# Language, expert and profile conditioned token layers with low-rank adapters and normalization

A Trainium2 kernel in raw Bass, and a series of changes to it. Each change is traced through the code, then its result is given.

The kernel handles 128 rows of 64 tokens in 16 blocks of 8 rows, and `steps` runs a software pipeline in which one step does the front of block n + 1, the main part of block n and the tail of block n - 1. TensorE multiplies float32 values split into a high and a low float32r part, ScalarE makes the high parts, and DVE and Pool make the low parts, the masks and the additions. The tail gathers per-row weights through ids loaded into registers and ends in a normalization with `bn_stats`, `bn_aggr` and a power of -0.5 on Pool. SP loads inputs and per-row vectors and stores the results. Named semaphores order all of this, with thresholds computed from the block number.

## The inputs

The reference program's inputs, by name, type and shape:

~~~text
x: float32 [128, 64, 256]
itok_B_0_3: int32 [128]
itok_B_0_7: int32 [128]
itok_B_0_6: int32 [128]
L0_cond_lora_A: float32 [4, 16, 256]
L0_cond_lora_B: float32 [4, 256, 16]
L0_cond_lang_embed: float32 [4, 256]
L1_cond_wi: float32 [1024, 256]
L1_cond_wo: float32 [256, 1024]
L1_cond_common_wi_a: float32 [16, 256]
L1_cond_common_wi_b: float32 [1024, 16]
L1_cond_common_wo_a: float32 [16, 1024]
L1_cond_common_wo_b: float32 [256, 16]
L1_cond_experts_wi_a: float32 [8, 16, 256]
L1_cond_experts_wi_b: float32 [8, 1024, 16]
L1_cond_experts_wo_a: float32 [8, 16, 1024]
L1_cond_experts_wo_b: float32 [8, 256, 16]
L2_cond_weight: float32 [8, 256, 256]
L2_cond_bias: float32 [8, 256]
L3_cond_down_w: float32 [8, 256, 128]
L3_cond_down_b: float32 [8, 128]
L3_cond_up_w: float32 [8, 128, 256]
L3_cond_up_b: float32 [8, 256]
L3_cond_ln_g: float32 [8, 256]
L3_cond_ln_b: float32 [8, 256]
~~~

## The kernel

This version passes the check below.

~~~python
from contextlib import ExitStack
import concourse.bass as bass
from concourse import mybir
F32 = mybir.dt.float32
F32R = mybir.dt.float32r
I32 = mybir.dt.int32
ALU = mybir.AluOpType
ACT = mybir.ActivationFunctionType
P = 128
ROWS, SEQ, D = 128, 64, 256
TOKENS = ROWS * SEQ
KD = D // P
F = 1024
KF = F // P
RANK, LANGS, EXPERTS, PROFILES = 16, 4, 8, 8
BOTTLE = 128
ALPHA = 2.0
EPS = 1e-5
BR = 8
BT = BR * SEQ
BLOCKS = ROWS // BR
HR = BR // 2
HT = HR * SEQ
PAIRS = HR // 2
ADDS = 2 * D + BOTTLE
CHUNK = 1024
def build(nc, xT, lang, expert, profile, lang_emb, common_wi_a, common_wi_bT, common_wo_a, common_wo_bT,
          weights, sub_b, prof_adds, prof_g, out):
    ctx = ExitStack()
    with ctx:
        def sb(name, shape, dt=F32):
            return ctx.enter_context(nc.sbuf_tensor(name, shape, dt))
        def sem(name):
            return ctx.enter_context(nc.semaphore(name))
        w_small = sb("w_small", [P, 2, CHUNK], F32R)
        w_ewib = sb("w_ewib", [P, 2, F], F32R)
        w_wi = sb("w_wi", [P, 2, KD * F], F32R)
        w_ewoa = sb("w_ewoa", [P, 2, KF * P], F32R)
        w_wo = sb("w_wo", [P, 2, KF * D], F32R)
        w_sub = sb("w_sub", [P, 2, KD * EXPERTS * D], F32R)
        w_down = sb("w_down", [P, 2, KD * PROFILES * BOTTLE], F32R)
        w_up = sb("w_up", [P, 2, PROFILES * D], F32R)
        w_la = w_small[:, :, 0:2 * P].rearrange("p s (k m) -> p s k m", k=KD)
        w_lb = w_small[:, :, 256:512]
        w_ewia = w_small[:, :, 512:768].rearrange("p s (k m) -> p s k m", k=KD)
        w_ewob = w_small[:, :, 768:1024]
        ids = sb("ids", [1, 2 * ROWS], I32)
        id_bc = sb("id_bc", [P, 2, ROWS], I32)
        id_f = sb("id_f", [P, 2, ROWS])
        group_i = sb("group_i", [P, 4], I32)
        group = sb("group", [P, 4])
        mask = sb("mask", [P, 2, ROWS])
        hot = sb("hot", [LANGS, ROWS])
        emb = sb("emb", [LANGS, D])
        emb_cols = sb("emb_cols", [P, KD, ROWS])
        ident = sb("ident", [P, P])
        x_in = sb("x_in", [P, KD, BT])
        x1 = sb("x1", [P, 2, KD, BT])
        x1p = sb("x1p", [P, 2, 2, KD, BT], F32R)
        tf = sb("tf", [P, BT])
        t2f = sb("t2f", [P, BT])
        t0p = sb("t0p", [P, BT], F32R)
        t1p = sb("t1p", [P, 2, BT], F32R)
        t2p = sb("t2p", [P, 2, BT], F32R)
        hp = sb("hp", [P, 2, 2, BT], F32R)
        xpad = sb("xpad", [P, 2, KD, HR * P], F32R)
        zpad = sb("zpad", [P, 2, HR * P], F32R)
        x3 = sb("x3", [P, 2, PAIRS * D])
        y = sb("y", [P, 2, PAIRS * D])
        z = sb("z", [P, PAIRS * BOTTLE])
        sub_bias = sb("sub_bias", [P, PAIRS, D])
        adds = sb("adds", [P, PAIRS, ADDS])
        gains = sb("gains", [P, PAIRS, D])
        stats = sb("stats", [P, PAIRS, 6])
        mv = sb("mv", [P, 2, PAIRS, 2])
        rstd = sb("rstd", [P, 2, PAIRS])
        minus_half = sb("minus_half", [P, PAIRS])
        eps = sb("eps", [P, PAIRS])
        stage = x1[:, :, :, :].rearrange("p s k t -> p s (k t)")
        ca_i, cb_i = t2f[0:RANK, 0:D], y[0:RANK, :, :].rearrange("r s f -> r (s f)")
        ca_o, cb_o = x3[0:RANK, :, :].rearrange("r s f -> r (s f)"), tf[0:RANK, 0:D]
        banks = [ctx.enter_context(nc.psum_tensor(f"bank{i}", [P, 512], F32)) for i in range(8)]
        h_bank = banks[0:2]
        x2_bank = banks[2:4]
        t2_bank = banks[4]
        x3_bank = [banks[5], banks[7]]
        x3t_bank = [banks[6], banks[5]]
        z_bank = [banks[7], banks[7]]
        zt_bank = [banks[5], banks[5]]
        y_bank = [banks[6], banks[5]]
        t0_bank = banks[6]
        x1_bank = [banks[6], banks[7]]
        t1_bank = banks[6]
        ids_landed = sem("ids_landed")
        tables_landed = sem("tables_landed")
        common_landed = sem("common_landed")
        stage_landed = [sem("stage0_landed"), sem("stage1_landed")]
        chunk_split = sem("chunk_split")
        consts_made = sem("consts_made")
        ident_made = sem("ident_made")
        setup_v = sem("setup_v")
        masks_made = sem("masks_made")
        emb_psum = sem("emb_psum")
        emb_made = sem("emb_made")
        common_psum = sem("common_psum")
        common_added = sem("common_added")
        chunk_hi = sem("chunk_hi")
        x_landed, xh_ready, xl_ready, xe_ready = sem("x_landed"), sem("xh_ready"), sem("xl_ready"), sem("xe_ready")
        t0_psum, t0_masked, t0_hi, t0_lo = sem("t0_psum"), sem("t0_masked"), sem("t0_hi"), sem("t0_lo")
        x1_psum, x1_full, x1_hi, x1_lo = sem("x1_psum"), sem("x1_full"), sem("x1_hi"), sem("x1_lo")
        t1_psum, t1_masked, t1_hi, t1_lo = sem("t1_psum"), sem("t1_masked"), sem("t1_hi"), sem("t1_lo")
        h_psum, h_hi, h_lo, h_used = sem("h_psum"), sem("h_hi"), sem("h_lo"), sem("h_used")
        t2_psum, t2_masked, t2_hi, t2_lo = sem("t2_psum"), sem("t2_masked"), sem("t2_hi"), sem("t2_lo")
        x2_psum, x2_full, x2_hi, x2_lo = sem("x2_psum"), sem("x2_full"), sem("x2_hi"), sem("x2_lo")
        x3_psum, x3_rows = sem("x3_psum"), sem("x3_rows")
        x3t_psum, x3t_hi, x3t_lo = sem("x3t_psum"), sem("x3t_hi"), sem("x3t_lo")
        z_psum, z_rows = sem("z_psum"), sem("z_rows")
        zt_psum, zt_hi, zt_lo = sem("zt_psum"), sem("zt_hi"), sem("zt_lo")
        y_base, x3_base = sem("y_base"), sem("x3_base")
        y_psum, y_rows, y_stats, y_moments = sem("y_psum"), sem("y_rows"), sem("y_stats"), sem("y_moments")
        var_eps, y_rstd, y_norm, y_gained, out_rows = sem("var_eps"), sem("y_rstd"), sem("y_norm"), sem("y_gained"), sem("out_rows")
        bias_landed, adds_landed, gains_landed = sem("bias_landed"), sem("adds_landed"), sem("gains_landed")
        out_stored = [sem("out0_stored"), sem("out1_stored")]
        block = ctx.enter_context(nc.Block())
        N_CHUNKS = weights.shape[0]
        CHUNKS = ([(w_small, 0)] + [(w_ewib, 0)] + [(w_wi, CHUNK * k) for k in range(KD)] + [(w_ewoa, 0)]
                  + [(w_wo, CHUNK * c) for c in range(2)] + [(w_sub, CHUNK * c) for c in range(4)]
                  + [(w_down, CHUNK * c) for c in range(2)] + [(w_up, CHUNK * c) for c in range(2)])
        assert len(CHUNKS) == N_CHUNKS
        WI_CHUNKS, WO_CHUNKS, SUB_CHUNKS = (2, 3), (5, 6), (7, 8, 9, 10)
        def f32(ap):
            return ap.bitcast(F32)
        def rows_of(v):
            return v.rearrange("p k (r c) -> p k r c", c=SEQ)
        def pad_x(part):
            return xpad[:, part, :, :].rearrange("p k (r c) -> p k r c", c=P)[:, :, :, 0:SEQ]
        def pad_z(part):
            return zpad[:, part, :].rearrange("p (r c) -> p r c", c=P)[:, :, 0:SEQ]
        def first_block(n):
            return isinstance(n, int) and n == 0
        def steps(eng, step):
            step(-1, 1, False, False, True)
            step(0, 0, True, False, True)
            step(1, 1, True, True, True)
            with eng.Fori(1, BLOCKS // 2 - 1) as i:
                step(2 * i, 0, True, True, True)
                step(2 * i + 1, 1, True, True, True)
            step(BLOCKS - 2, 0, True, True, True)
            step(BLOCKS - 1, 1, True, True, False)
            step(BLOCKS, 0, False, True, False)
        @block.sync
        def _(sp):
            sp.dma_start(ids[0:1, 0:ROWS], expert).then_inc(ids_landed, 16)
            sp.dma_start(ids[0:1, ROWS:2 * ROWS], profile).then_inc(ids_landed, 16)
            sp.dma_start(stage[:, 0, :], weights[0]).then_inc(stage_landed[0], 16)
            sp.dma_start(id_bc[:, 0, :], lang.partition_broadcast(P)).then_inc(tables_landed, 16)
            sp.dma_start(id_bc[:, 1, :], expert.partition_broadcast(P)).then_inc(tables_landed, 16)
            sp.dma_start(emb[:, :], lang_emb).then_inc(tables_landed, 16)
            sp.dma_start(stage[:, 1, :], weights[1]).then_inc(stage_landed[1], 16)
            sp.dma_start(ca_i, common_wi_a).then_inc(common_landed, 16)
            sp.dma_start(cb_i, common_wi_bT).then_inc(common_landed, 16)
            sp.dma_start(ca_o, common_wo_a).then_inc(common_landed, 16)
            sp.dma_start(cb_o, common_wo_bT).then_inc(common_landed, 16)
            for c in range(2, N_CHUNKS):
                sp.wait_ge(chunk_split, c - 1)
                sp.dma_start(stage[:, c % 2, :], weights[c]).then_inc(stage_landed[c % 2], 16)
            sp.wait_ge(ids_landed, 32)
            def row_ids(base, row0):
                return [sp.value_load(ids[0:1, bass.ds(base + row0 + r, 1)], min_val=0, max_val=EXPERTS - 1)
                        for r in range(HR)]
            def step(n, par, main, tail, front):
                blk_t, blk_f = n - 1, n + 1
                if front:
                    if main:
                        sp.wait_ge(x1_full, 2 * blk_f)
                    sp.dma_start(x_in[:, :, :], xT[:, :, bass.ds(blk_f * BT, BT)]).then_inc(x_landed, 16)
                if tail:
                    for half in range(2):
                        done = 2 * blk_t + half
                        row0 = blk_t * BR + half * HR
                        es = row_ids(0, row0)
                        sp.wait_ge(x3_rows, done)
                        for r in range(HR):
                            q = slice((r % 2) * SEQ, (r % 2) * SEQ + SEQ)
                            sp.dma_start(sub_bias[q, r // 2, :],
                                         sub_b[bass.ds(es[r], 1), :].rearrange("a c -> (a c)").partition_broadcast(SEQ)).then_inc(bias_landed, 16)
                        ps = row_ids(ROWS, row0)
                        sp.wait_ge(x3_base, done)
                        sp.wait_ge(z_rows, done)
                        for r in range(HR):
                            q = slice((r % 2) * SEQ, (r % 2) * SEQ + SEQ)
                            sp.dma_start(adds[q, r // 2, :],
                                         prof_adds[bass.ds(ps[r], 1), :].rearrange("a c -> (a c)").partition_broadcast(SEQ)).then_inc(adds_landed, 16)
                        sp.wait_ge(y_gained, done)
                        for r in range(HR):
                            q = slice((r % 2) * SEQ, (r % 2) * SEQ + SEQ)
                            sp.dma_start(gains[q, r // 2, :],
                                         prof_g[bass.ds(ps[r], 1), :].rearrange("a c -> (a c)").partition_broadcast(SEQ)).then_inc(gains_landed, 16)
                        if half == 1:
                            store(blk_t, 0)
                    store(blk_t, 1)
            def store(blk, half):
                sp.wait_ge(out_rows, 2 * blk + half + 1)
                dst = out[bass.ds(blk * BT + half * HT, HT), :].rearrange("(t p) c -> p t c", p=P)
                sp.dma_start(dst, y[:, half, :].rearrange("p (t c) -> p t c", c=D)).then_inc(out_stored[half], 16)
            steps(sp, step)
            sp.wait_ge(out_stored[0], 16 * BLOCKS)
            sp.wait_ge(out_stored[1], 16 * BLOCKS)
        @block.tensor
        def _(pe):
            def mm3(bank, w, x, first, last, skip=False):
                nc.tensor.matmul(bank, w(0), x(0), start=first, stop=False, skip_group_check=skip)
                nc.tensor.matmul(bank, w(1), x(0), start=False, stop=False, skip_group_check=skip)
                return nc.tensor.matmul(bank, w(0), x(1), start=False, stop=last, skip_group_check=skip)
            pe.wait_ge(masks_made, 1)
            for k in range(KD):
                last = nc.tensor.matmul(t2_bank[:, k * ROWS:(k + 1) * ROWS], emb[:, k * P:(k + 1) * P], hot[:, :],
                                        start=True, stop=True)
            last.then_inc(emb_psum, 1)
            pe.wait_ge(common_landed, 64)
            for k in range(KD):
                for j in range(2):
                    last = nc.tensor.matmul(banks[2 * k + j][:, :], ca_i[:, k * P:(k + 1) * P],
                                            cb_i[:, j * 512:(j + 1) * 512], start=True, stop=True)
                last.then_inc(common_psum, 1)
            pe.wait_ge(emb_made, 1)
            for m in range(KF):
                last = nc.tensor.matmul(banks[4 + m // 2][:, (m % 2) * D:(m % 2) * D + D], ca_o[:, m * P:(m + 1) * P],
                                        cb_o, start=True, stop=True)
                if m % 4 == 3:
                    last.then_inc(common_psum, 1)
            pe.wait_ge(ids_landed, 32)
            pe.wait_ge(ident_made, 2)
            pe.wait_ge(consts_made, 2)
            def w_of(t, lo, n=P):
                return lambda part: t[:, part, lo:lo + n]
            def row_ids(base, row0):
                return [pe.value_load(ids[0:1, bass.ds(base + row0 + r, 1)], min_val=0, max_val=EXPERTS - 1)
                        for r in range(HR)]
            def hidden(n, par, m):
                if m >= 2 or not first_block(n):
                    pe.wait_ge(h_lo, 8 * n + m - 1)
                bank = h_bank[m % 2][:, :]
                if m == 0:
                    pe.wait_ge(x1_hi, n + 1)
                    pe.wait_ge(x1_lo, n + 1)
                for k in range(KD):
                    mm3(bank, w_of(w_wi, k * F + m * P), lambda part: x1p[:, par, part, k, :], k == 0, False)
                if m == 0:
                    pe.wait_ge(t1_hi, n + 1)
                    pe.wait_ge(t1_lo, n + 1)
                mm3(bank, w_of(w_ewib, m * P), lambda part: t1p[:, part, :], False, True).then_inc(h_psum, 1)
            def outputs(n, m):
                if m == 0:
                    pe.wait_ge(x2_full, 2 * n)
                    pe.wait_ge(t2_masked, n)
                pe.wait_ge(h_hi, 8 * n + m + 1)
                pe.wait_ge(h_lo, 8 * n + m + 1)
                hid = lambda part: hp[:, m % 2, part, :]
                mm3(t2_bank[:, :], w_of(w_ewoa, m * P), hid, m == 0, m == KF - 1)
                for k in range(KD):
                    last = mm3(x2_bank[k][:, :], w_of(w_wo, m * D + k * P), hid, m == 0, False)
                last.then_inc(h_used, 1)
            def t0(blk, par):
                if not first_block(blk):
                    pe.wait_ge(t1_masked, blk)
                pe.wait_ge(xh_ready, blk + 1)
                pe.wait_ge(xl_ready, blk + 1)
                for k in range(KD):
                    last = mm3(t0_bank[:, :], lambda part: w_la[:, part, k, :],
                               lambda part: x1p[:, par, part, k, :], k == 0, k == KD - 1)
                last.then_inc(t0_psum, 1)
            def x1_cols(blk):
                pe.wait_ge(t0_masked, blk + 1)
                pe.wait_ge(t0_hi, blk + 1)
                pe.wait_ge(t0_lo, blk + 1)
                for k in range(KD):
                    for part in range(2):
                        last = nc.tensor.matmul(x1_bank[k][:, :], w_lb[:, part, k * P:(k + 1) * P], t0p[:, :],
                                                start=part == 0, stop=part == 1)
                    last.then_inc(x1_psum, 1)
            def t1(blk, par):
                pe.wait_ge(x1_full, 2 * blk + 2)
                pe.wait_ge(x1_hi, blk + 1)
                pe.wait_ge(x1_lo, blk + 1)
                for k in range(KD):
                    last = mm3(t1_bank[:, :], lambda part: w_ewia[:, part, k, :],
                               lambda part: x1p[:, par, part, k, :], k == 0, k == KD - 1)
                last.then_inc(t1_psum, 1)
            def x2_cols(blk):
                pe.wait_ge(t2_hi, blk + 1)
                pe.wait_ge(t2_lo, blk + 1)
                for k in range(KD):
                    last = mm3(x2_bank[k][:, :], w_of(w_ewob, k * P), lambda part: t2p[:, part, :], False, True)
                last.then_inc(x2_psum, 1)
            def window(t, r):
                lo = r * P - (r % 2) * SEQ
                return lambda part: t(part)[:, lo:lo + P]
            def x3_of(blk, half):
                es = row_ids(0, blk * BR + half * HR)
                pe.wait_ge(x2_hi, 2 * blk + half + 1)
                pe.wait_ge(x2_lo, 2 * blk + half + 1)
                for r in range(HR):
                    bank = x3_bank[half][:, (r // 2) * D:(r // 2) * D + D]
                    for k in range(KD):
                        last = mm3(bank, window(lambda part: xpad[:, part, k, :], r),
                                   lambda part: w_sub[:, part, bass.ds(es[r] * D + k * EXPERTS * D, D)],
                                   r % 2 == 0 and k == 0, r % 2 == 1 and k == KD - 1)
                last.then_inc(x3_psum, 1)
            def x3t(blk, half):
                pe.wait_ge(x3_rows, 2 * blk + half + 1)
                for k in range(KD):
                    for t in range(PAIRS):
                        last = nc.tensor.transpose(x3t_bank[half][:, k * HT + t * P:k * HT + (t + 1) * P],
                                                   x3[:, half, t * D + k * P:t * D + (k + 1) * P], ident[:, :])
                last.then_inc(x3t_psum, 1)
            def z_of(blk, half):
                ps = row_ids(ROWS, blk * BR + half * HR)
                pe.wait_ge(x3t_hi, 2 * blk + half + 1)
                pe.wait_ge(x3t_lo, 2 * blk + half + 1)
                for r in range(HR):
                    bank = z_bank[half][:, (r // 2) * BOTTLE:(r // 2) * BOTTLE + BOTTLE]
                    for k in range(KD):
                        last = mm3(bank, window(lambda part: xpad[:, part, k, :], r),
                                   lambda part: w_down[:, part, bass.ds(ps[r] * BOTTLE + k * PROFILES * BOTTLE, BOTTLE)],
                                   r % 2 == 0 and k == 0, r % 2 == 1 and k == KD - 1)
                last.then_inc(z_psum, 1)
                return ps
            def zt(blk, half):
                pe.wait_ge(z_rows, 2 * blk + half + 1)
                for t in range(PAIRS):
                    last = nc.tensor.transpose(zt_bank[half][:, t * P:(t + 1) * P],
                                               z[:, t * BOTTLE:(t + 1) * BOTTLE], ident[:, :])
                last.then_inc(zt_psum, 1)
            def y_of(blk, half, ps):
                pe.wait_ge(zt_hi, 2 * blk + half + 1)
                pe.wait_ge(zt_lo, 2 * blk + half + 1)
                for r in range(HR):
                    last = mm3(y_bank[half][:, (r // 2) * D:(r // 2) * D + D],
                               window(lambda part: zpad[:, part, :], r),
                               lambda part: w_up[:, part, bass.ds(ps[r] * D, D)], r % 2 == 0, r % 2 == 1)
                last.then_inc(y_psum, 1)
            def step(n, par, main, tail, front):
                blk_t, blk_f = n - 1, n + 1
                if main:
                    hidden(n, par, 0)
                if tail:
                    outputs(blk_t, KF - 1)
                if main:
                    hidden(n, par, 1)
                if tail:
                    x2_cols(blk_t)
                if main:
                    outputs(n, 0)
                    hidden(n, par, 2)
                if tail:
                    pe.wait_ge(y_rows, 2 * blk_t)
                    x3_of(blk_t, 0)
                if main:
                    outputs(n, 1)
                if tail:
                    if main:
                        pe.wait_ge(t1_masked, n + 1)
                    x3t(blk_t, 0)
                if main:
                    hidden(n, par, 3)
                if tail:
                    if main:
                        pe.wait_ge(x1_full, 2 * n + 2)
                    ps = z_of(blk_t, 0)
                if main:
                    outputs(n, 2)
                if tail:
                    zt(blk_t, 0)
                if main:
                    hidden(n, par, 4)
                if tail:
                    y_of(blk_t, 0, ps)
                    x3_of(blk_t, 1)
                if main:
                    outputs(n, 3)
                if tail:
                    x3t(blk_t, 1)
                if front:
                    if tail:
                        pe.wait_ge(y_rows, 2 * blk_t + 1)
                    t0(blk_f, 1 - par)
                if main:
                    hidden(n, par, 5)
                if tail:
                    ps = z_of(blk_t, 1)
                if main:
                    outputs(n, 4)
                if tail:
                    zt(blk_t, 1)
                if main:
                    hidden(n, par, 6)
                if front:
                    x1_cols(blk_f)
                if tail:
                    y_of(blk_t, 1, ps)
                if main:
                    outputs(n, 5)
                    hidden(n, par, 7)
                if front:
                    t1(blk_f, 1 - par)
                if main:
                    outputs(n, 6)
            pe.wait_ge(chunk_split, N_CHUNKS)
            steps(pe, step)
        @block.scalar
        def _(act):
            def copy(dst, src, scale=1.0):
                return nc.scalar.activation(dst, src, ACT.Copy, scale=scale)
            act.wait_ge(emb_psum, 1)
            copy(emb_cols[:, :, :].rearrange("p k r -> p (k r)"), t2_bank[:, 0:KD * ROWS]).then_inc(emb_made, 1)
            for c, (dst, col) in enumerate(CHUNKS):
                if c in WI_CHUNKS + WO_CHUNKS + SUB_CHUNKS:
                    act.wait_ge(common_added, 1 + (WI_CHUNKS + WO_CHUNKS + SUB_CHUNKS).index(c))
                else:
                    act.wait_ge(stage_landed[c % 2], 16 * (c // 2 + 1))
                if c == 0:
                    copy(dst[:, 0, 0:768], stage[:, 0, 0:768])
                    copy(dst[:, 0, 768:1024], stage[:, 0, 768:1024], ALPHA).then_inc(chunk_hi, 1)
                else:
                    copy(dst[:, 0, col:col + CHUNK], stage[:, c % 2, :], ALPHA if c == 1 else 1.0).then_inc(chunk_hi, 1)
            def step(n, par, main, tail, front):
                blk_t, blk_f = n - 1, n + 1
                def h(m):
                    if m >= 2 or not first_block(n):
                        act.wait_ge(h_used, 8 * n + m - 1)
                    act.wait_ge(h_psum, 8 * n + m + 1)
                    nc.scalar.activation(hp[:, m % 2, 0, :], h_bank[m % 2][:, :], ACT.Relu).then_inc(h_hi, 1)
                def x2(half):
                    act.wait_ge(z_psum, 2 * blk_t + half)
                    act.wait_ge(x2_full, 2 * blk_t + 2)
                    copy(pad_x(0), rows_of(x1[:, 1 - par, :, half * HT:(half + 1) * HT])).then_inc(x2_hi, 1)
                def x3t(half):
                    act.wait_ge(x3t_psum, 2 * blk_t + half + 1)
                    copy(pad_x(0), rows_of(x3t_bank[half][:, :].rearrange("p (k t) -> p k t", k=KD))).then_inc(x3t_hi, 1)
                def zt(half):
                    act.wait_ge(y_psum, 2 * blk_t + half)
                    act.wait_ge(zt_psum, 2 * blk_t + half + 1)
                    nc.scalar.activation(pad_z(0), zt_bank[half][:, 0:HT].rearrange("p (r c) -> p r c", c=SEQ),
                                         ACT.Relu).then_inc(zt_hi, 1)
                if main:
                    h(0)
                if tail:
                    act.wait_ge(x2_psum, blk_t)
                    act.wait_ge(t2_masked, blk_t + 1)
                    copy(t2p[:, 0, :], t2f[:, :]).then_inc(t2_hi, 1)
                if main:
                    h(1)
                if tail:
                    x2(0)
                if front:
                    if main:
                        act.wait_ge(h_psum, 8 * n)
                    act.wait_ge(x_landed, 16 * blk_f + 16)
                    copy(x1p[:, 1 - par, 0, :, :].rearrange("p k t -> p (k t)"),
                         x_in[:, :, :].rearrange("p k t -> p (k t)")).then_inc(xh_ready, 1)
                if main:
                    h(2)
                if tail:
                    x3t(0)
                if main:
                    h(3)
                if tail:
                    x2(1)
                    zt(0)
                if main:
                    h(4)
                if tail:
                    x3t(1)
                if front:
                    if main:
                        act.wait_ge(x1_psum, 2 * blk_f)
                    act.wait_ge(t0_masked, blk_f + 1)
                    copy(t0p[:, :], tf[:, :]).then_inc(t0_hi, 1)
                if main:
                    h(5)
                if tail:
                    zt(1)
                if main:
                    h(6)
                if front:
                    act.wait_ge(x1_full, 2 * blk_f + 2)
                    copy(x1p[:, 1 - par, 0, :, :].rearrange("p k t -> p (k t)"),
                         x1[:, 1 - par, :, :].rearrange("p k t -> p (k t)")).then_inc(x1_hi, 1)
                if main:
                    h(7)
                if front:
                    if main:
                        act.wait_ge(h_psum, 8 * n + 8)
                    act.wait_ge(t1_masked, blk_f + 1)
                    copy(t1p[:, 0, :], tf[:, :]).then_inc(t1_hi, 1)
            steps(act, step)
        @block.vector
        def _(dve):
            V = nc.vector
            dve.wait_ge(consts_made, 1)
            V.memset(f32(xpad[:, :, :, :]), 0.0)
            V.memset(f32(zpad[:, :, :]), 0.0)
            V.memset(eps[:, :], EPS)
            V.memset(minus_half[:, :], -0.5).then_inc(consts_made, 1)
            V.tensor_scalar(group_i[:, 1:2], group_i[:, 2:3], 4, None, ALU.arith_shift_right).then_inc(setup_v, 1)
            dve.wait_ge(setup_v, 1)
            V.tensor_scalar(group_i[:, 0:1], group_i[:, 1:2], 3, None, ALU.bitwise_and).then_inc(setup_v, 1)
            dve.wait_ge(setup_v, 2)
            V.tensor_copy(group[:, 0:3], group_i[:, 0:3]).then_inc(setup_v, 1)
            dve.wait_ge(tables_landed, 48)
            V.tensor_copy(id_f[:, :, :], id_bc[:, :, :]).then_inc(setup_v, 1)
            dve.wait_ge(setup_v, 4)
            V.tensor_scalar(mask[:, 0, :], id_f[:, 0, :], group[:, 0:1], None, ALU.is_equal)
            V.tensor_scalar(mask[:, 1, :], id_f[:, 1, :], group[:, 1:2], None, ALU.is_equal)
            V.tensor_scalar(hot[:, :], id_f[0:LANGS, 0, :], group[0:LANGS, 2:3], None,
                            ALU.is_equal).then_inc(masks_made, 1)
            added = 0
            for c, (dst, col) in enumerate(CHUNKS):
                src = stage[:, c % 2, :]
                if c in WI_CHUNKS + WO_CHUNKS + SUB_CHUNKS:
                    dve.wait_ge(stage_landed[c % 2], 16 * (c // 2 + 1))
                    if c in WI_CHUNKS:
                        k = c - WI_CHUNKS[0]
                        dve.wait_ge(common_psum, k + 1)
                        parts = [banks[2 * k], banks[2 * k + 1]]
                    elif c in WO_CHUNKS:
                        q = c - WO_CHUNKS[0]
                        dve.wait_ge(common_psum, 3 + q)
                        parts = [banks[4 + 2 * q], banks[5 + 2 * q]]
                    if c in SUB_CHUNKS:
                        dve.wait_ge(ident_made, 2)
                        k = (c - SUB_CHUNKS[0]) // 2
                        diag = src.rearrange("p (e o) -> p e o", o=D)[:, :, k * P:(k + 1) * P]
                        last = V.tensor_tensor(diag, diag, ident[:, :].unsqueeze(1).broadcast_to([P, 4, P]), ALU.add)
                    else:
                        for j in range(2):
                            s = src[:, j * 512:(j + 1) * 512]
                            last = V.scalar_tensor_tensor(out=s, in0=parts[j][:, :], scalar=ALPHA, in1=s,
                                                          op0=ALU.mult, op1=ALU.add)
                    last.then_inc(common_added, 1)
                    added += 1
                    dve.wait_ge(common_added, added)
                dve.wait_ge(chunk_hi, c + 1)
                if c == 0:
                    V.tensor_tensor(dst[:, 1, 0:768], src[:, 0:768], f32(dst[:, 0, 0:768]), ALU.subtract)
                    last = V.scalar_tensor_tensor(out=dst[:, 1, 768:1024], in0=src[:, 768:1024], scalar=ALPHA,
                                                  in1=f32(dst[:, 0, 768:1024]), op0=ALU.mult, op1=ALU.subtract)
                else:
                    last = V.scalar_tensor_tensor(out=dst[:, 1, col:col + CHUNK], in0=src,
                                                  scalar=ALPHA if c == 1 else 1.0,
                                                  in1=f32(dst[:, 0, col:col + CHUNK]), op0=ALU.mult, op1=ALU.subtract)
                last.then_inc(chunk_split, 1)
            def step(n, par, main, tail, front):
                blk_t, blk_f = n - 1, n + 1
                def h(m):
                    dve.wait_ge(h_hi, 8 * n + m + 1)
                    if m == 7 and tail:
                        dve.wait_ge(y_stats, 2 * blk_t + 2)
                    V.scalar_tensor_tensor(out=hp[:, m % 2, 1, :], in0=h_bank[m % 2][:, :], scalar=0.0,
                                           in1=f32(hp[:, m % 2, 0, :]), op0=ALU.max, op1=ALU.subtract).then_inc(h_lo, 1)
                def masked(dst, bank, which, blk):
                    m = mask[:, which, bass.ds(blk * BR, BR)].unsqueeze(2).broadcast_to([P, BR, SEQ])
                    return V.tensor_tensor(dst.rearrange("p (r c) -> p r c", c=SEQ),
                                           bank[:, :].rearrange("p (r c) -> p r c", c=SEQ), m, ALU.mult)
                def x3_(half):
                    dve.wait_ge(x3_psum, 2 * blk_t + half + 1)
                    dve.wait_ge(bias_landed, 16 * HR * (2 * blk_t + half + 1))
                    dve.wait_ge(out_rows, 2 * blk_t)
                    V.tensor_tensor(x3[:, half, :], x3_bank[half][:, :],
                                    sub_bias[:, :, :].rearrange("p t c -> p (t c)"), ALU.add).then_inc(x3_rows, 1)
                def x3t(half):
                    dve.wait_ge(x3t_hi, 2 * blk_t + half + 1)
                    if half == 1:
                        dve.wait_ge(y_stats, 2 * blk_t + 1)
                    V.tensor_tensor(pad_x(1), rows_of(x3t_bank[half][:, :].rearrange("p (k t) -> p k t", k=KD)),
                                    f32(pad_x(0)), ALU.subtract).then_inc(x3t_lo, 1)
                def z_(half):
                    dve.wait_ge(z_psum, 2 * blk_t + half + 1)
                    dve.wait_ge(adds_landed, 16 * HR * (2 * blk_t + half + 1))
                    V.tensor_tensor(z[:, :].rearrange("p (t c) -> p t c", c=BOTTLE),
                                    z_bank[half][:, 0:PAIRS * BOTTLE].rearrange("p (t c) -> p t c", c=BOTTLE),
                                    adds[:, :, 2 * D:ADDS], ALU.add).then_inc(z_rows, 1)
                def zt(half):
                    dve.wait_ge(zt_hi, 2 * blk_t + half + 1)
                    V.scalar_tensor_tensor(out=pad_z(1), in0=zt_bank[half][:, 0:HT].rearrange("p (r c) -> p r c", c=SEQ),
                                           scalar=0.0, in1=f32(pad_z(0)), op0=ALU.max, op1=ALU.subtract).then_inc(zt_lo, 1)
                def y_(half):
                    dve.wait_ge(y_psum, 2 * blk_t + half + 1)
                    dve.wait_ge(y_base, 2 * blk_t + half + 1)
                    V.tensor_tensor(y[:, half, :], y_bank[half][:, :], y[:, half, :], ALU.add).then_inc(y_rows, 1)
                def stat(half):
                    dve.wait_ge(y_rows, 2 * blk_t + half + 1)
                    for t in range(PAIRS):
                        last = V.bn_stats(stats[:, t, :], y[:, half, t * D:(t + 1) * D])
                    last.then_inc(y_stats, 1)
                def aggregate(half):
                    if not main:
                        dve.wait_ge(y_stats, 2 * blk_t + half + 1)
                    for t in range(PAIRS):
                        last = V.bn_aggr(mv[:, half, t, :], stats[:, t, :])
                    last.then_inc(y_moments, 1)
                def normalize(half):
                    dve.wait_ge(y_rstd, 2 * blk_t + half + 1)
                    for t in range(PAIRS):
                        v = y[:, half, t * D:(t + 1) * D]
                        last = V.tensor_scalar(v, v, mv[:, half, t, 0:1], rstd[:, half, t:t + 1],
                                               ALU.subtract, ALU.mult)
                    last.then_inc(y_norm, 1)
                if main:
                    h(0)
                if tail:
                    dve.wait_ge(h_used, 8 * blk_t + 8)
                    dve.wait_ge(t2_lo, blk_t)
                    masked(t2f[:, :], t2_bank, 1, blk_t).then_inc(t2_masked, 1)
                if main:
                    h(1)
                if tail:
                    dve.wait_ge(x2_psum, blk_t + 1)
                    for k in range(KD):
                        V.tensor_tensor(x1[:, 1 - par, k, :], x2_bank[k][:, :], x1[:, 1 - par, k, :],
                                        ALU.add).then_inc(x2_full, 1)
                if main:
                    h(2)
                if tail:
                    x3_(0)
                    x3t(0)
                if main:
                    h(3)
                if tail:
                    z_(0)
                    zt(0)
                if main:
                    h(4)
                if tail:
                    y_(0)
                    x3_(1)
                    stat(0)
                    x3t(1)
                    aggregate(0)
                if front:
                    if main:
                        dve.wait_ge(t1_lo, blk_f)
                    dve.wait_ge(t0_psum, blk_f + 1)
                    masked(tf[:, :], t0_bank, 0, blk_f).then_inc(t0_masked, 1)
                if main:
                    h(5)
                if front:
                    dve.wait_ge(t0_hi, blk_f + 1)
                    V.tensor_tensor(t0p[SEQ:P, :], tf[SEQ:P, :], f32(t0p[SEQ:P, :]), ALU.subtract).then_inc(t0_lo, 1)
                if tail:
                    normalize(0)
                    z_(1)
                    zt(1)
                if main:
                    h(6)
                if front:
                    if tail:
                        dve.wait_ge(x2_hi, 2 * blk_t + 2)
                        dve.wait_ge(x2_lo, 2 * blk_t + 2)
                    dve.wait_ge(xe_ready, blk_f + 1)
                    for k in range(KD):
                        dve.wait_ge(x1_psum, 2 * blk_f + k + 1)
                        V.tensor_tensor(x1[:, 1 - par, k, :], x1_bank[k][:, :], x_in[:, k, :],
                                        ALU.add).then_inc(x1_full, 1)
                if tail:
                    y_(1)
                    stat(1)
                if main:
                    h(7)
                if tail:
                    aggregate(1)
                if front:
                    dve.wait_ge(t0_lo, blk_f + 1)
                    dve.wait_ge(t1_psum, blk_f + 1)
                    masked(tf[:, :], t1_bank, 1, blk_f).then_inc(t1_masked, 1)
                if tail:
                    normalize(1)
            dve.wait_ge(chunk_split, N_CHUNKS)
            steps(dve, step)
        @block.gpsimd
        def _(pool):
            G = nc.gpsimd
            G.iota(group_i[:, 2:3], pattern=[[0, 1]], base=0, channel_multiplier=1).then_inc(consts_made, 1)
            G.memset(ident[:, :], 0.0).then_inc(ident_made, 1)
            pool.wait_ge(ident_made, 1)
            G.affine_select(out=ident[:, :], in_=ident[:, :], compare_op=ALU.not_equal, fill=1.0, base=0,
                            pattern=[[-1, P]], channel_multiplier=1).then_inc(ident_made, 1)
            pool.wait_ge(emb_made, 1)
            pool.wait_ge(consts_made, 2)
            def step(n, par, main, tail, front):
                blk_t, blk_f = n - 1, n + 1
                def x2(half):
                    pool.wait_ge(x2_hi, 2 * blk_t + half + 1)
                    G.tensor_tensor(pad_x(1), rows_of(x1[:, 1 - par, :, half * HT:(half + 1) * HT]), f32(pad_x(0)),
                                    ALU.subtract).then_inc(x2_lo, 1)
                def base(half):
                    done = 2 * blk_t + half
                    pool.wait_ge(x3_rows, done + 1)
                    pool.wait_ge(adds_landed, 16 * HR * (done + 1))
                    pool.wait_ge(out_stored[half], 16 * blk_t)
                    x3v = x3[:, half, :].rearrange("p (t c) -> p t c", c=D)
                    G.tensor_tensor(y[:, half, :].rearrange("p (t c) -> p t c", c=D), x3v, adds[:, :, 0:D],
                                    ALU.add).then_inc(y_base, 1)
                    pool.wait_ge(x3t_psum, done + 1)
                    pool.wait_ge(y_base, done + 1)
                    G.tensor_tensor(x3v, x3v, adds[:, :, D:2 * D], ALU.add).then_inc(x3_base, 1)
                def inverse_deviation(half):
                    pool.wait_ge(y_moments, 2 * blk_t + half + 1)
                    G.tensor_tensor(rstd[:, half, :], mv[:, half, :, 1], eps[:, :], ALU.add).then_inc(var_eps, 1)
                    pool.wait_ge(var_eps, 2 * blk_t + half + 1)
                    G.tensor_tensor(rstd[:, half, :], rstd[:, half, :], minus_half[:, :], ALU.pow).then_inc(y_rstd, 1)
                def finish(half):
                    done = 2 * blk_t + half
                    pool.wait_ge(y_norm, done + 1)
                    pool.wait_ge(gains_landed, 16 * HR * (done + 1))
                    G.tensor_tensor(y[:, half, :], y[:, half, :], gains[:, :, :].rearrange("p t c -> p (t c)"),
                                    ALU.mult).then_inc(y_gained, 1)
                    pool.wait_ge(y_gained, done + 1)
                    pool.wait_ge(x3_base, done + 1)
                    G.tensor_tensor(y[:, half, :], y[:, half, :], x3[:, half, :], ALU.add).then_inc(out_rows, 1)
                if tail:
                    pool.wait_ge(t2_hi, blk_t + 1)
                    G.tensor_tensor(t2p[:, 1, :], t2f[:, :], f32(t2p[:, 0, :]), ALU.subtract).then_inc(t2_lo, 1)
                    x2(0)
                if front:
                    pool.wait_ge(xh_ready, blk_f + 1)
                    G.tensor_tensor(x1p[:, 1 - par, 1, :, :].rearrange("p k t -> p (k t)"),
                                    x_in[:, :, :].rearrange("p k t -> p (k t)"),
                                    f32(x1p[:, 1 - par, 0, :, :]).rearrange("p k t -> p (k t)"),
                                    ALU.subtract).then_inc(xl_ready, 1)
                    pool.wait_ge(xl_ready, blk_f + 1)
                    for k in range(KD):
                        e = emb_cols[:, k, bass.ds(blk_f * BR, BR)].unsqueeze(2).broadcast_to([P, BR, SEQ])
                        v = x_in[:, k, :].rearrange("p (r c) -> p r c", c=SEQ)
                        last = G.tensor_tensor(v, v, e, ALU.add)
                    last.then_inc(xe_ready, 1)
                if tail:
                    base(0)
                    x2(1)
                    base(1)
                if tail:
                    inverse_deviation(0)
                    finish(0)
                if front:
                    pool.wait_ge(x1_hi, blk_f + 1)
                    G.tensor_tensor(x1p[:, 1 - par, 1, :, :].rearrange("p k t -> p (k t)"),
                                    x1[:, 1 - par, :, :].rearrange("p k t -> p (k t)"),
                                    f32(x1p[:, 1 - par, 0, :, :]).rearrange("p k t -> p (k t)"),
                                    ALU.subtract).then_inc(x1_lo, 1)
                if tail:
                    inverse_deviation(1)
                if front:
                    pool.wait_ge(t1_hi, blk_f + 1)
                    G.tensor_tensor(t1p[:, 1, :], tf[:, :], f32(t1p[:, 0, :]), ALU.subtract).then_inc(t1_lo, 1)
                if tail:
                    finish(1)
            steps(pool, step)
def _layouts(i):
    import numpy as np
    c = np.ascontiguousarray
    tiles = lambda a: a.reshape(-1, P, a.shape[-1]).transpose(1, 0, 2).reshape(P, -1)
    la = i["L0_cond_lora_A"].reshape(LANGS * RANK, D).T
    la = np.concatenate([la, la], 1)
    lb = i["L0_cond_lora_B"].transpose(0, 2, 1).reshape(LANGS * RANK, D)
    lb = np.concatenate([lb, lb], 0)
    ewia = i["L1_cond_experts_wi_a"].reshape(EXPERTS * RANK, D).T
    ewib = i["L1_cond_experts_wi_b"].transpose(0, 2, 1).reshape(EXPERTS * RANK, F)
    ewoa = i["L1_cond_experts_wo_a"].reshape(EXPERTS * RANK, F).T
    ewob = i["L1_cond_experts_wo_b"].transpose(0, 2, 1).reshape(EXPERTS * RANK, D)
    sub = i["L2_cond_weight"].transpose(2, 0, 1).reshape(D, EXPERTS * D)
    down = i["L3_cond_down_w"].transpose(1, 0, 2).reshape(D, PROFILES * BOTTLE)
    up = i["L3_cond_up_w"].transpose(1, 0, 2).reshape(BOTTLE, PROFILES * D)
    w = np.concatenate([tiles(la), lb, tiles(ewia), ewob, ewib, tiles(i["L1_cond_wi"].T), tiles(ewoa),
                        tiles(i["L1_cond_wo"].T), tiles(sub), tiles(down), up], 1)
    w = w.reshape(P, -1, CHUNK).transpose(1, 0, 2)
    return {
        "xT": c(i["x"].reshape(TOKENS, KD, P).transpose(2, 1, 0)),
        "lang": c(i["itok_B_0_3"].reshape(ROWS)), "expert": c(i["itok_B_0_7"].reshape(ROWS)),
        "profile": c(i["itok_B_0_6"].reshape(ROWS)),
        "lang_emb": c(i["L0_cond_lang_embed"]),
        "common_wi_a": c(i["L1_cond_common_wi_a"]), "common_wi_bT": c(i["L1_cond_common_wi_b"].T),
        "common_wo_a": c(i["L1_cond_common_wo_a"]), "common_wo_bT": c(i["L1_cond_common_wo_b"].T),
        "weights": c(w), "sub_b": c(i["L2_cond_bias"]),
        "prof_adds": c(np.concatenate([i["L3_cond_up_b"], i["L3_cond_ln_b"], i["L3_cond_down_b"]], 1)),
        "prof_g": c(i["L3_cond_ln_g"]),
    }
def kernel(**inputs):
    import numpy as np
    import concourse.bacc as bacc
    from concourse.bass_utils import run_bass_kernel_spmd
    arrays = _layouts({k: np.asarray(v) for k, v in inputs.items()})
    nc = bacc.Bacc("TRN2", target_bir_lowering=False, num_devices=1)
    args = [nc.dram_tensor(f"in_{k}", a.shape, mybir.dt.from_np(a.dtype), kind="ExternalInput").ap()
            for k, a in arrays.items()]
    out = nc.dram_tensor("out_rows", (TOKENS, D), F32, kind="ExternalOutput").ap()
    build(nc, *args, out)
    r = run_bass_kernel_spmd(nc, [{f"in_{k}": a for k, a in arrays.items()}], core_ids=[0])
    return r.results[0]["out_rows"].reshape(ROWS, SEQ, D)
~~~

## The check

Each version is built for the chip and then run in the instruction-level simulator with its race detector on. The run must end, and the outputs must be finite and agree with the reference within bounds. A version can fail by a data race (a PSUM bank conflict among them), a semaphore race, a deadlock, NaN or inf, wrong values, a read of memory that it has not written, or a refusal by the build. The simulator fills memory that was never written with NaN and refuses most reads of bytes that still belong to an earlier tile.

## Change 1, to the kernel above

~~~diff
--- before.py
+++ after.py
@@ -75,7 +75,6 @@
         mv = sb("mv", [P, 2, PAIRS, 2])
         rstd = sb("rstd", [P, 2, PAIRS])
         minus_half = sb("minus_half", [P, PAIRS])
-        eps = sb("eps", [P, PAIRS])
         stage = x1[:, :, :, :].rearrange("p s k t -> p s (k t)")
         ca_i, cb_i = t2f[0:RANK, 0:D], y[0:RANK, :, :].rearrange("r s f -> r (s f)")
         ca_o, cb_o = x3[0:RANK, :, :].rearrange("r s f -> r (s f)"), tf[0:RANK, 0:D]
@@ -141,11 +140,9 @@
         def steps(eng, step):
             step(-1, 1, False, False, True)
             step(0, 0, True, False, True)
-            step(1, 1, True, True, True)
-            with eng.Fori(1, BLOCKS // 2 - 1) as i:
-                step(2 * i, 0, True, True, True)
+            with eng.Fori(0, (BLOCKS - 2) // 2) as i:
                 step(2 * i + 1, 1, True, True, True)
-            step(BLOCKS - 2, 0, True, True, True)
+                step(2 * i + 2, 0, True, True, True)
             step(BLOCKS - 1, 1, True, True, False)
             step(BLOCKS, 0, False, True, False)
         @block.sync
@@ -499,9 +496,8 @@
         def _(dve):
             V = nc.vector
             dve.wait_ge(consts_made, 1)
-            V.memset(f32(xpad[:, :, :, :]), 0.0)
-            V.memset(f32(zpad[:, :, :]), 0.0)
-            V.memset(eps[:, :], EPS)
+            V.memset(xpad[:, :, :, :], 0.0)
+            V.memset(zpad[:, :, :], 0.0)
             V.memset(minus_half[:, :], -0.5).then_inc(consts_made, 1)
             V.tensor_scalar(group_i[:, 1:2], group_i[:, 2:3], 4, None, ALU.arith_shift_right).then_inc(setup_v, 1)
             dve.wait_ge(setup_v, 1)
@@ -571,8 +567,6 @@
                                     sub_bias[:, :, :].rearrange("p t c -> p (t c)"), ALU.add).then_inc(x3_rows, 1)
                 def x3t(half):
                     dve.wait_ge(x3t_hi, 2 * blk_t + half + 1)
-                    if half == 1:
-                        dve.wait_ge(y_stats, 2 * blk_t + 1)
                     V.tensor_tensor(pad_x(1), rows_of(x3t_bank[half][:, :].rearrange("p (k t) -> p k t", k=KD)),
                                     f32(pad_x(0)), ALU.subtract).then_inc(x3t_lo, 1)
                 def z_(half):
@@ -707,7 +701,7 @@
                     G.tensor_tensor(x3v, x3v, adds[:, :, D:2 * D], ALU.add).then_inc(x3_base, 1)
                 def inverse_deviation(half):
                     pool.wait_ge(y_moments, 2 * blk_t + half + 1)
-                    G.tensor_tensor(rstd[:, half, :], mv[:, half, :, 1], eps[:, :], ALU.add).then_inc(var_eps, 1)
+                    G.tensor_scalar(rstd[:, half, :], mv[:, half, :, 1], EPS, None, ALU.add).then_inc(var_eps, 1)
                     pool.wait_ge(var_eps, 2 * blk_t + half + 1)
                     G.tensor_tensor(rstd[:, half, :], rstd[:, half, :], minus_half[:, :], ALU.pow).then_inc(y_rstd, 1)
                 def finish(half):
@@ -739,6 +733,9 @@
                     base(0)
                     x2(1)
                     base(1)
+                if front:
+                    pool.wait_ge(t0_hi, blk_f + 1)
+                    G.tensor_tensor(t0p[SEQ:P, :], tf[SEQ:P, :], f32(t0p[SEQ:P, :]), ALU.subtract).then_inc(t0_lo, 1)
                 if tail:
                     inverse_deviation(0)
                     finish(0)
~~~

This change folds `step(1)` and `step(BLOCKS - 2)` into `Fori`, drops `eps` for an immediate `EPS`, memsets `xpad` and `zpad` without `f32`, removes a `y_stats` wait from DVE's `x3t`, and adds a `t0p` subtraction on Pool. Two things are to be checked: whether `t0p[SEQ:P, :]` is subtracted exactly once per `t0_lo` count consumed, and whether `stats` is complete before `aggregate(0)` reads it.

DVE still issues `V.tensor_tensor(t0p[SEQ:P, :], tf[SEQ:P, :], f32(t0p[SEQ:P, :]), ALU.subtract)`, and Pool now issues the same in-place subtraction after the same `t0_hi` count. Each block gives two `t0_lo` increments, so `x1_cols(1)` passes its wait for 2 on block 0 alone, and the second subtraction turns the low part back into the high part. That is a fault of the run. For `stats`, steps with `main` have no `y_stats` wait between the `bn_stats` of `stat(0)` and the `bn_aggr` of `aggregate(0)`; the one instruction of `x3t(1)` lies between them and no semaphore orders the pair.

Both places matter only in execution, and the build comes first. `xpad` and `zpad` are declared `F32R`. After `dve.wait_ge(consts_made, 1)` the vector block's first instruction is `V.memset(xpad[:, :, :, :], 0.0)`, whose output dtype is float32r. MEMSET has no float32r write, while `minus_half` and `ident` are F32 tiles. The build stops at the `xpad` line, before the `zpad` one.

Verdict: the build refuses it.

Result: the version was refused by the build.

~~~text
AssertionError: memset: ap has dtype dt.float32r, which MEMSET cannot write (the compiler back end fails NEFF generation with NCC_IXCG864, an ISA check); memset a float32 bitcast of the access pattern instead, ap.bitcast(dt.float32), which fills it with the constant's float32 bits (a float32r matmul truncates the low 12 mantissa bits of whatever the tile holds)
  line 794, in kernel: build(nc, *args, out)
  line 495, in build: @block.vector
  line 499, in _: V.memset(xpad[:, :, :, :], 0.0)
~~~

## Change 2, to the kernel above

~~~diff
--- before.py
+++ after.py
@@ -141,11 +141,9 @@
         def steps(eng, step):
             step(-1, 1, False, False, True)
             step(0, 0, True, False, True)
-            step(1, 1, True, True, True)
-            with eng.Fori(1, BLOCKS // 2 - 1) as i:
-                step(2 * i, 0, True, True, True)
+            with eng.Fori(0, (BLOCKS - 2) // 2) as i:
                 step(2 * i + 1, 1, True, True, True)
-            step(BLOCKS - 2, 0, True, True, True)
+                step(2 * i + 2, 0, True, True, True)
             step(BLOCKS - 1, 1, True, True, False)
             step(BLOCKS, 0, False, True, False)
         @block.sync
~~~

In `steps`, the separate calls for block 1 and block `BLOCKS - 2` move into the `Fori` loop, which now starts at 0 and runs an odd step, then an even one. Two things are to be checked: whether every engine still runs each block once, in order, with the matching `par`, and whether semaphore thresholds and `bass.ds` offsets computed from `i` are right at `i` equal to 0.

`BLOCKS` is 16, so `eng.Fori(0, (BLOCKS - 2) // 2)` takes `i` from 0 to 6. `step(2 * i + 1, 1, True, True, True)` covers 1, 3, up to 13, and `step(2 * i + 2, 0, True, True, True)` covers 2, 4, up to 14, alternating. With -1, 0, 15 and 16 outside the loop, each engine runs -1 to 16 in order. `front` holds for -1 to 14, `main` for 0 to 15 and `tail` for 1 to 16, sixteen times each, and odd steps have `par` 1, even ones 0.

At `i` equal to 0 the odd step has n = 1, `blk_t` = 0 and `blk_f` = 2. Waits for `done` = 0 pass at once, which suits buffers on their first use. `hidden(n, par, 0)` waits for `h_lo` at 7, the count after m = 6 of block 0 freed `h_bank[0]`. `first_block` singles out the integer 0, and block 0 is still `step(0, 0, True, False, True)`. `bass.ds` starts at column 0 in `mask` for the tail and at 1024 in `xT`; at `i` = 6, `blk_f` = 15 ends exactly at 8192.

Verdict: it passes the check.

Result: the version passed the check.

## Change 3, on top of change 2

~~~diff
--- before.py
+++ after.py
@@ -593,8 +593,7 @@
                         last = V.bn_stats(stats[:, t, :], y[:, half, t * D:(t + 1) * D])
                     last.then_inc(y_stats, 1)
                 def aggregate(half):
-                    if not main:
-                        dve.wait_ge(y_stats, 2 * blk_t + half + 1)
+                    dve.wait_ge(y_stats, 2 * blk_t + half + 1)
                     for t in range(PAIRS):
                         last = V.bn_aggr(mv[:, half, t, :], stats[:, t, :])
                     last.then_inc(y_moments, 1)
~~~

In `aggregate`, the DVE wait on `y_stats` now runs in every step with a tail, instead of only when `main` is false. Two things are to be checked: whether `stat(half)` always brings `y_stats` to `2 * blk_t + half + 1` earlier in the DVE stream, inside `Fori` too, and whether `stats` keeps the values of that half until `bn_aggr` reads them.

`stat(half)` issues two `bn_stats` and raises `y_stats` once, on the last. In a tail step DVE's order is `y_(0)`, `x3_(1)`, `stat(0)`, `x3t(1)`, `aggregate(0)`, and later `y_(1)`, `stat(1)`, then `aggregate(1)`. Two increments per block make the count `2 * blk_t + 1` after `stat(0)` and `2 * blk_t + 2` after `stat(1)`, the two thresholds. In `Fori`, `blk_t` is `2 * i` or `2 * i + 1` and each body step runs both calls, so the sequence stays unbroken from 1 to 32. Each increment comes from an instruction ahead of the wait in DVE's own queue.

`stats` has one slot, `[P, PAIRS, 6]`. `aggregate(0)` raises `y_moments`, Pool answers with `y_rstd`, and `normalize(0)` waits for `2 * blk_t + 1` of it before DVE reaches `stat(1)`. So the first `bn_aggr` pair has finished when `stat(1)` overwrites the slot. `normalize(1)` waits for `2 * blk_t + 2` in the same way before the next step's `stat(0)`. Between `stat(half)` and its `aggregate(half)`, `x3t(1)` and `h(7)` write `xpad` and `hp`.

Verdict: it passes the check.

Result: the version passed the check.
